# A change to a kernel

A Trainium2 kernel in raw Bass. Each change is traced through the code before it is run; then its result is given, and at the end why.

## The inputs

From the reference program:

~~~python
kernel_name = 'mk_seq_postln_d2_jaxref_r8_9fad40'
~~~

The reference program's inputs, by name, type and shape:

~~~text
L0_attn_x: float32 [32, 256, 128]
L0_attn_Wq: float32 [128, 128]
L0_attn_Wk: float32 [128, 128]
L0_attn_Wv: float32 [128, 128]
L0_attn_Wp: float32 [128, 128]
L0_attn_bp: float32 [128]
L0_attn_rel_embed: float32 [256, 128]
L0_ffn_router_w: float32 [128, 14]
L0_ffn_rms_w: float32 [14, 128]
L0_ffn_w1: float32 [14, 128, 256]
L0_ffn_w2: float32 [14, 256, 128]
L0_ffn_rms_w_s: float32 [2, 128]
L0_ffn_w1_s: float32 [2, 128, 256]
L0_ffn_w2_s: float32 [2, 256, 128]
L1_attn_ln1_g: float32 [128]
L1_attn_ln1_b: float32 [128]
L1_attn_Wk: float32 [128, 128]
L1_attn_Wv: float32 [128, 128]
L1_attn_Wr: float32 [128, 128]
L1_attn_Wo: float32 [128, 128]
L1_attn_time_decay: float32 [128]
L1_attn_time_first: float32 [128]
L1_attn_mix_k: float32 [128]
L1_attn_mix_v: float32 [128]
L1_attn_mix_r: float32 [128]
L1_attn_ln2_g: float32 [128]
L1_attn_ln2_b: float32 [128]
L1_attn_Wfk: float32 [128, 512]
L1_attn_Wfv: float32 [512, 128]
L1_attn_Wfr: float32 [128, 128]
L1_ffn_ln1_w: float32 [128]
L1_ffn_ln1_b: float32 [128]
L1_ffn_in_proj_w: float32 [384, 128]
L1_ffn_in_proj_b: float32 [384]
L1_ffn_out_proj_w: float32 [128, 128]
L1_ffn_out_proj_b: float32 [128]
L1_ffn_ln2_w: float32 [128]
L1_ffn_ln2_b: float32 [128]
L1_ffn_router_w: float32 [8, 128]
L1_ffn_w1: float32 [8, 128, 256]
L1_ffn_w2: float32 [8, 256, 128]
~~~

## The kernel

This version passes the check below. Parts that the changes do not touch are left out, as marked.

~~~python
from contextlib import ExitStack
import concourse.bass as bass
from concourse import mybir
ALU = mybir.AluOpType
ACT = mybir.ActivationFunctionType
AX = mybir.AxisListType
F32 = mybir.dt.float32
BF16 = mybir.dt.bfloat16
I32 = mybir.dt.int32
P = 128
B, T, D = 32, 256, 128
TOK = B * T
BLK = T // P
NPG = P // B
NT = TOK // P
NH, HD = 16, 8
# ... lines 17 to 24 left out
def scope(nc, ctx, tag):
    def sb(name, shape, dt=F32):
        return ctx.enter_context(nc.sbuf_tensor(f"{tag}_{name}", shape, dt))
    def psum(name):
        return ctx.enter_context(nc.psum_tensor(f"{tag}_{name}", [P, 512], F32))
# ... lines 30 to 48 left out
    return sb, psum, sem
class Core:
    def __init__(self, nc, ctx, a):
# ... lines 52 to 54 left out
        self.ident = sb("ident", [P, P])
# ... lines 56 to 64 left out
        self.vector_passed, self.pool_passed, self.sync_passed = (
            ctx.enter_context(nc.semaphore(x)) for x in ("vector_passed", "pool_passed", "sync_passed"))
# ... lines 67 to 72 left out
def setup(nc, c):
    with ExitStack() as ctx:
        sb, psum, sem = scope(nc, ctx, "setup")
# ... lines 76 to 79 left out
        def _(pool):
            nc.gpsimd.memset(c.ident[:, :], 0.0).then_inc(filled, 1)
# ... lines 82 to 95 left out
class Heads:
    SLOTS, AHEAD, RAWS, MV, STORES = 3, 9, 3, 32, 4
    def __init__(self, nc, ctx):
        sb, psum, sem = scope(nc, ctx, "heads")
# ... lines 100 to 131 left out
def project_heads(nc, c, heads):
# ... lines 133 to 135 left out
    with ExitStack() as ctx:
        sb, psum, sem = scope(nc, ctx, "project")
# ... lines 138 to 216 left out
        def _(act):
# ... lines 218 to 229 left out
            for i in range(PARTS // 2):
                for u in range(2):
                    for j in range(PART):
# ... lines 233 to 235 left out
                        nc.scalar.copy(qk[j][:, :], qk_bank[j % 2][:, :]).then_inc(qk_out, 1)
# ... lines 237 to 256 left out
def wait_past(eng, sem, value):
    if not isinstance(value, int) or value > 0:
        eng.wait_ge(sem, value)
def attend_relative(nc, c, heads_in):
# ... lines 261 to 266 left out
    LAG, RING = 4, 8
# ... lines 268 to 273 left out
    with ExitStack() as ctx:
        sb, psum, sem = scope(nc, ctx, "attend")
# ... lines 276 to 285 left out
        s_bank, t_bank, o_bank = [psum(f"score_bank{j}") for j in range(3)], [psum(f"turn_bank{j}") for j in range(2)], psum("out_bank")
        consts_in, x_in = sem("consts_in"), sem("x_in")
        qk_made, summed, first_centred, centred, turned, exped, pv_done = (
            sem(n) for n in ("qk_made", "summed", "first_centred", "centred", "turned", "exped", "pv_done"))
# ... lines 290 to 341 left out
        def _(pe):
# ... lines 343 to 367 left out
            def bank_free(t, what):
                at = order.index(what)
                if t == 0:
                    wait_past(pe, exped, what - LAG)
# ... lines 372 to 380 left out
                if isinstance(before, int):
                    wait_past(pe, exped, NH * now + before - LAG + 1)
                else:
                    pe.wait_ge(drained, extra_no(now, before))
            def turn(t, h):
                bank_free(t, h)
                n = NH * t + h - LAG
                pe.wait_ge(first_centred, n + 1)
                pe.wait_ge(centred, n + 1)
                bank = bank_of(h)
                for j in range(3):
                    mm = nc.tensor.transpose(bank[:, j * P:(j + 1) * P], score[:, (h - LAG) % RING, j * P:(j + 1) * P], c.ident[:, :])
                mm.then_inc(turned, 1)
            def extra(t, what):
                bank_free(t, what)
                bank = bank_of(what)
                if what == "heads":
                    pe.wait_ge(drained, extra_no(t, "outs1"))
                    for j in range(BLK):
                        mm = nc.tensor.transpose(bank[:, j * P:(j + 1) * P], heads[:, j, :, :].rearrange("p h d -> p (h d)"),
                                                 c.ident[:, :])
# ... lines 402 to 407 left out
                else:
                    half = int(what[-1])
                    pe.wait_ge(outs_ready, 2 * (t - 1) + half + 1)
                    for k in range(FOLD * BLK):
                        q, j = k // BLK, k % BLK
                        mm = nc.tensor.transpose(bank[:, k * P:(k + 1) * P], outs[:, FOLD * half + q, j * P:(j + 1) * P], c.ident[:, :])
                mm.then_inc(extra_made, 1)
            def mix(t, s, v):
# ... lines 416 to 424 left out
                for g in range(QUAD):
                    m = QUAD * quad + g
                    nc.tensor.matmul(o_bank[MV * g:MV * (g + 1), lo:lo + T], now[:, 0, m, :], prob_t[:, m % RING, 0:T],
                                     start=True, stop=False)
                for g in range(QUAD):
                    m = QUAD * quad + g
                    mm = nc.tensor.matmul(o_bank[MV * g:MV * (g + 1), lo + P:lo + T], now[:, 1, m, :], prob_t[:, m % RING, T:W],
                                          start=False, stop=True)
                mm.then_inc(pv_done, 1)
            def batch(t):
                v = t % 3
                first, last = t == 0, t == B
                for s in range(STEPS):
# ... lines 438 to 446 left out
                    if not (first and h < LAG) and not (last and h >= LAG):
                        turn(t, h)
                        turn(t, h + 1)
# ... lines 450 to 457 left out
        def _(act):
            def move_relative(no, ring, half):
                act.wait_ge(rel_made, no + 1)
                nc.scalar.copy(raw[:, ring, 2 * half:2 * half + 2, :], r_bank[:, :, 0:W]).then_inc(rel_moved, 1)
            def exponents(t, h):
                n = NH * t + h - LAG
                act.wait_ge(turned, n + 1)
                wait_past(act, pv_done, NQ * t + h // QUAD - 1 - 1)
                nc.scalar.activation(prob_t[:, (h - LAG) % RING, :], bank_of(h)[:, 0:W], ACT.Exp).then_inc(exped, 1)
            def centre(t, h):
                act.wait_ge(summed, NH * t + h + 1)
                nc.scalar.activation(score[:, h % RING, 0:P], score[:, h % RING, 0:P], ACT.Identity,
                                     bias=extreme[:, h % RING, 0:1], scale=-1.0).then_inc(first_centred, 1)
            def outputs_out(t, half):
# ... lines 472 to 474 left out
                nc.scalar.copy(outs[:, 2 * half:2 * half + 2, :].rearrange("p q t -> p (q t)"), o_bank[:, :]
                               ).then_inc(outs_ready, 1)
            def batch(t):
                first, last = t == 0, t == B
                for s in range(STEPS):
# ... lines 480 to 492 left out
                    if not (first and h < LAG) and not (last and h >= LAG):
# ... lines 494 to 500 left out
        def _(dve):
            def sum_scores(t, h, v):
# ... lines 503 to 505 left out
                wait_past(dve, turned, n - RING + 1)
                bank, row = s_bank[(v + h) % 3], h % RING
                nc.vector.tensor_tensor_reduce(
                    score[:, row, 0:P], bank[:, 0:P], rel[:, quad, h % QUAD, 0:P],
                    -SM_SCALE, 3.0e38, ALU.add, ALU.min, extreme[:, row, 0:1])
                nc.vector.tensor_tensor_reduce(
                    score[:, row, P:W], bank[:, P:W], rel[:, quad, h % QUAD, P:W],
                    SM_SCALE, -3.0e38, ALU.add, ALU.max, extreme[:, row, 1:2]).then_inc(summed, 1)
            def centre(t, h):
                dve.wait_ge(summed, NH * t + h + 1)
                nc.vector.tensor_scalar(score[:, h % RING, P:W], score[:, h % RING, P:W], extreme[:, h % RING, 1:2], None,
# ... lines 517 to 589 left out
        def _(pool):
            def take_values(t, v):
                wait_past(pool, pv_done, NQ * (t - 2))
                for k in range(BLK):
                    copy = nc.gpsimd.tensor_copy(v_now[v][:, k, :, 0:HD + 1], values[:, BLK * t + k, :, :])
                copy.then_inc(v_ready, 1)
# ... lines 596 to 625 left out
TOPK = 2
# ... lines 627 to 631 left out
GROUPS, TAKEN, LOADED = 2, 8, 4
# ... lines 633 to 635 left out
NPAIR = PAIRED * (PAIRED - 1) // 2
PAIR_STEPS = (TOK + NPAIR * (P - 1)) // P
ROW = 2 * D + 2
NOWHERE = 65536.0
FETCHED, HELD = 16, 24
# ... lines 641 to 651 left out
class Choice:
    def __init__(self, nc, ctx, name):
        self.slots = ctx.enter_context(nc.sbuf_tensor(f"{name}_slots", [P, NT * TOPK], I32))
        self.gates = ctx.enter_context(nc.sbuf_tensor(f"{name}_gates", [P, NT, TOPK], F32))
class Experts:
# ... lines 657 to 664 left out
    def prepare_choice(self, nc, ctx, choice):
# ... lines 666 to 668 left out
        self.slots, self.gates = choice.slots, choice.gates
# ... lines 670 to 674 left out
class Pairs:
    def __init__(self, nc, ctx):
        sb = lambda what, shape, dt=F32: ctx.enter_context(nc.sbuf_tensor(f"pair_{what}", shape, dt))
        self.take, self.put = sb("take", [P, PAIR_STEPS], I32), sb("put", [P, PAIR_STEPS], I32)
        self.table = sb("table", [1, -(-2 * PAIR_STEPS // LOADED) * LOADED], I32)
class Shared:
    def __init__(self, nc, kept, ctx, c, ex):
# ... lines 682 to 686 left out
        self.hid = [sb(f"hid{u}", [P, 4, T]) for u in range(2)]
        self.acc = [sb(f"acc{u}", [P, BLK * D]) for u in range(2)]
        self.weights_in, self.scaled, self.made, self.ready, self.acc_done, self.acc_out, self.added = (
            sem(x) for x in ("weights_in", "scaled", "made", "ready", "acc_done", "acc_out", "added"))
    def use(self, banks):
        self.hid_bank, self.acc_bank = banks[0:2], banks[2]
        self.acc_apart = True
    def use_two(self, banks):
        self.hid_bank, self.acc_bank = banks, banks[0]
        self.acc_apart = False
    def hidden(self, pe, t):
        if not self.acc_apart:
            wait_past(pe, self.acc_out, t)
        for k in range(4):
            if k % 2 == 0:
                wait_past(pe, self.ready, 2 * (t - 1) + k // 2 + 1)
            mm = self.nc.tensor.matmul(self.hid_bank[k // 2][:, k % 2 * T:(k % 2 + 1) * T],
                                       self.w1[:, k // 2, k % 2 * P:(k % 2 + 1) * P], self.zt[:, t * T:(t + 1) * T], start=True, stop=True)
            if k % 2:
                mm.then_inc(self.made, 1)
    def output(self, pe, t):
        pe.wait_ge(self.ready, 2 * t + 2)
        wait_past(pe, self.acc_out, t)
        for j in range(BLK):
            for k in range(4):
                mm = self.nc.tensor.matmul(self.acc_bank[:, j * D:(j + 1) * D], self.hid[t % 2][:, k, j * P:(j + 1) * P],
                                           self.w2[:, k, :], start=k == 0, stop=k == 3)
        mm.then_inc(self.acc_done, 1)
    def activate(self, act, t):
        wait_past(act, self.acc_done, t - 1)
        for b in range(2):
            act.wait_ge(self.made, 2 * t + b + 1)
            self.nc.scalar.activation(self.hid[t % 2][:, 2 * b:2 * b + 2, :].rearrange("p k t -> p (k t)"), self.hid_bank[b][:, :],
                                      ACT.Silu).then_inc(self.ready, 1)
    def keep_sum(self, act, t):
        act.wait_ge(self.acc_done, t + 1)
        wait_past(act, self.added, t - 1)
        self.nc.scalar.copy(self.acc[t % 2][:, :], self.acc_bank[:, 0:BLK * D]).then_inc(self.acc_out, 1)
    def add(self, pool, t):
        rows = self.c.rows[:, BLK * t:BLK * (t + 1), :].rearrange("p j d -> p (j d)")
        pool.wait_ge(self.acc_out, t + 1)
        self.nc.gpsimd.tensor_tensor(rows, rows, self.acc[t % 2][:, :], ALU.add).then_inc(self.added, 1)
def send_to_experts(nc, c, ex, shared, scale, bias):
    with ExitStack() as ctx:
        sb, psum, sem = scope(nc, ctx, f"{ex.name}_gate")
# ... lines 732 to 734 left out
def score_tokens(nc, c, ex, logit, shared, scale, bias):
    a, n = c.a, ex.n
    PART = 16
    with ExitStack() as ctx:
        sb, psum, sem = scope(nc, ctx, f"{ex.name}_score")
# ... lines 740 to 743 left out
        turn_bank, logit_bank = ([psum(f"{x}{u}") for u in range(2)] for x in ("turn_bank", "logit_bank"))
        if shared:
            zt = lambda g: shared.zt[:, g * GRP * P:(g + 1) * GRP * P]
            shared.use([psum(f"shared_bank{k}") for k in range(3)])
            unread_bank = psum("unread_bank")
        else:
            kept_zt = [sb(f"zt{u}", [P, GRP * P]) for u in range(2)]
            zt = lambda g: kept_zt[g % 2][:, :]
            fold_bank = psum("fold_bank")
            hidden = psum("hidden_bias")[:, 0:2 * n].rearrange("p (e k) -> p e k", k=2)
# ... lines 754 to 757 left out
        z_ready, turned, zt_done, scored, kept = (
            sem(x) for x in ("z_ready", "turned", "zt_done", "scored", "kept"))
# ... lines 760 to 783 left out
        def _(pe):
            if shared:
                for k in range(6):
                    nc.tensor.matmul(unread_bank[:, :], c.ident[:, :], c.rows[:, 4 * k:4 * k + 4, :].rearrange("p j d -> p (j d)"),
# ... lines 788 to 793 left out
            def turn(g):
                pe.wait_ge(z_ready, g + 1)
                wait_past(pe, zt_done, g - 1)
                for j in range(GRP):
                    mm = nc.tensor.transpose(turn_bank[g % 2][:, j * P:(j + 1) * P], ex.z[:, GRP * g + j, :], c.ident[:, :])
                mm.then_inc(turned, 1)
# ... lines 800 to 806 left out
            def shared_experts(g):
# ... lines 808 to 810 left out
                if (g - FIRST) % 2 == 0:
                    shared.hidden(pe, t)
                else:
                    shared.output(pe, t)
            def bias_of_hidden():
                pe.wait_ge(experts_in, 48)
                for e in range(n):
                    for k in range(2):
                        mm = nc.tensor.matmul(hidden[:, e, k:k + 1], ex.w1[:, e, k * P:(k + 1) * P], shift[:, :],
                                              start=True, stop=True)
                mm.then_inc(multiplied, 1)
            turn(0)
            for g in range(groups):
                if g + 1 < groups:
                    turn(g + 1)
# ... lines 826 to 831 left out
        def _(act):
# ... lines 833 to 836 left out
            for g in range(groups):
                act.wait_ge(turned, g + 1)
                if not shared:
                    wait_past(act, scored, g - 1)
                nc.scalar.copy(zt(g), turn_bank[g % 2][:, :]).then_inc(zt_done, 1)
                if shared and g > FIRST:
                    t = (g - 1 - FIRST) // 2
                    if (g - 1 - FIRST) % 2 == 0:
                        shared.activate(act, t)
                    else:
                        shared.keep_sum(act, t)
                if g == groups - 2 and bias is not None:
                    act.wait_ge(multiplied, 1)
                    nc.scalar.copy(ex.w1[:, :, H2:], hidden[:, :, :]).then_inc(hidden_kept, 1)
# ... lines 851 to 911 left out
def choose_experts(nc, c, ex, logit, shared):
    n = ex.n
    names = ("peak", "centred", "total", "recip", "gate", "g0", "is0", "score0", "best0", "first0", "rest",
# ... lines 915 to 918 left out
    with ExitStack() as ctx:
        sb, psum, sem = scope(nc, ctx, f"{ex.name}_choose")
        earlier_f, earlier, every = sb("earlier_f", [P, P]), sb("earlier", [P, P], BF16), sb("every", [P, P], BF16)
        rank_i, rank_f = sb("rank_int", [P, n], I32), sb("rank", [P, n])
        tile_i, tile_f = sb("tile_int", [1, GROUPS, ex.group_steps], I32), sb("tile_no", [1, GROUPS, ex.group_steps])
        peak, total, recip = (sb(x, [P, NT]) for x in ("peak", "total", "recip"))
# ... lines 925 to 940 left out
        COLS, S = PART * TOPK, ex.group_steps
# ... lines 942 to 947 left out
        rank_bank, tile_bank = ([psum(f"{x}{u}") for u in range(2)] for x in ("rank_bank", "tile_bank"))
        token_bank = tile_bank[0]
        if shared:
            shared.use([psum(f"shared_bank{k}") for k in range(3)])
            unread_bank = psum("unread_bank")
# ... lines 953 to 970 left out
        def _(act):
            act.wait_ge(vector_did, vec(0, "centred"))
            nc.scalar.activation(e_x[:, :, :], centred[:, :, :], ACT.Exp).then_inc(exped, 1)
            if shared:
                for t in range(SCORED, EARLY):
                    shared.activate(act, t)
# ... lines 977 to 980 left out
        def _(pe):
            def shared_experts(t):
                if shared:
                    shared.hidden(pe, t)
# ... lines 985 to 997 left out
            for k in range(3):
                nc.tensor.matmul(unread_bank[:, :], c.ident[:, :], ones[:, :, :, :].rearrange("p g e j -> p (g e j)")[:, 0:512], start=True, stop=True)
# ... lines 1000 to 1012 left out
        def _(dve):
# ... lines 1014 to 1027 left out
            nc.vector.tensor_reduce(total[:, :], e_x[:, :, :], AX.X, ALU.add).then_inc(vector_did, 1)
            did("total")
            nc.vector.reciprocal(recip[:, :], total[:, :]).then_inc(vector_did, 1)
# ... lines 1031 to 1131 left out
            for k in range(TOPK):
                if shared:
                    nc.vector.tensor_tensor(ex.gates[:, :, k], top[:, k, :], gate_inv[:, :], ALU.mult)
                else:
                    nc.vector.tensor_copy(ex.gates[:, :, k], top[:, k, :])
# ... lines 1137 to 1149 left out
def route(nc, c, ex, shared):
    a = c.a
    S, CH, RING, DEEP = ex.group_steps, 4, 8, 3
# ... lines 1153 to 1155 left out
    with ExitStack() as ctx:
        sb, psum, sem = scope(nc, ctx, f"{ex.name}_route")
        at_low, at_token = ([sb(f"{x}{u}", [P, w]) for u in range(2)] for x, w in (("at_low", P), ("at_token", S)))
        valued, inverse_made, listed = sem("valued"), sem("inverse_made"), sem("listed")
        rows_sb, y = sb("rows_sb", [P, TAKEN, D]), sb("y", [P, 2, CH, D])
        w1_now = [sb(f"w1_now{r}", [P, H2 + 2]) for r in range(RING)]
        rows_t, hid = ([sb(f"{x}{u}", shape) for u in range(DEEP)] for x, shape in (("rows_t", [P, P]), ("hid", [P, 2, P])))
        banks = [psum(f"bank{k}") for k in range(8)]
        hid_bank, token_bank = banks[0:2], banks[2]
        turn_bank, y_bank = banks[3:4], banks[4:6]
        TURNS, YS = len(turn_bank), len(y_bank)
        taken = c.indirect[f"{ex.name}_taken"]
        rows_out = [sem(f"rows_out{r}") for r in range(2)]
        w1_in = [sem(f"w1_in{r}") for r in range(RING)]
        turned, rows_ready, hid_made, hid_ready, y_made, y_ready = (
            sem(x) for x in ("turned", "rows_ready", "hid_made", "hid_ready", "y_made", "y_ready"))
        shared.use_two(banks[6:8])
        every = STEPS // (B - EARLY)
        late = {every * k + j: (t, what) for k, t in enumerate(range(EARLY, B)) for j, what in ((2, "hidden"), (5, "output"))}
# ... lines 1175 to 1180 left out
        def _(pool):
            pool.wait_ge(c.tokens_out[ex.name], 16 * 4)
            for s in range(STEPS):
                if s == S:
                    pool.wait_ge(listed, 1)
                wait_past(pool, turned, s - TAKEN + 1)
                nc.gpsimd.indirect_dma_start(rows_sb[:, s % TAKEN, :], None, c.tokens,
# ... lines 1188 to 1190 left out
        def _(sp):
            for s in range(STEPS):
                if s % LOADED == 0:
                    experts = experts_of(mybir.EngineType.SP, s)
                if s >= RING:
                    sp.wait_ge(hid_made, s - RING + 1)
                sp.dma_start(w1_now[s % RING][:, :], flat(ex.w1[:, bass.ds(experts[s % LOADED], 1), :])).then_inc(w1_in[s % RING], 16)
            for r in range(RING):
                sp.wait_ge(w1_in[r], 16 * len(range(r, STEPS, RING)))
# ... lines 1200 to 1202 left out
        def _(pe):
            def turn(s):
                pe.wait_ge(taken[s % TAKEN], 16 * (s // TAKEN + 1))
                wait_past(pe, rows_ready, s - TURNS + 1)
                nc.tensor.transpose(turn_bank[s % TURNS][:, 0:P], rows_sb[:, s % TAKEN, :], c.ident[:, :]
                                    ).then_inc(turned, 1)
            def hidden(s):
                u, r = s % 2, s % RING
                pe.wait_ge(w1_in[r], 16 * (s // RING + 1))
                pe.wait_ge(rows_ready, s + 1)
                wait_past(pe, hid_ready, s - 1)
                for k in range(2):
                    mm = nc.tensor.matmul(hid_bank[u][:, k * P:(k + 1) * P], w1_now[r][:, k * P:(k + 1) * P],
                                          rows_t[s % DEEP][:, :], start=True, stop=True)
                mm.then_inc(hid_made, 1)
            def output(s, e):
                pe.wait_ge(hid_ready, s + 1)
                wait_past(pe, y_ready, s - YS + 1)
                for k in range(2):
                    w = flat(ex.w2[:, bass.ds(e, 1), k * D:(k + 1) * D])
                    mm = nc.tensor.matmul(y_bank[s % YS][:, 0:D], hid[s % DEEP][:, k, :], w, start=k == 0, stop=k == 1)
# ... lines 1224 to 1228 left out
            turn(0)
            turn(1)
            hidden(0)
            turn(2)
            hidden(1)
            for s in range(STEPS):
                if s % LOADED == 0:
                    experts = experts_of(mybir.EngineType.PE, s)
                if s + 3 < STEPS:
                    turn(s + 3)
                if s + 2 < STEPS:
                    hidden(s + 2)
# ... lines 1241 to 1243 left out
                if s in late:
                    t, what = late[s]
                    if what == "hidden":
                        shared.hidden(pe, t)
# ... lines 1248 to 1250 left out
        def _(act):
# ... lines 1252 to 1256 left out
            def rows_transposed(s):
                act.wait_ge(turned, s + 1)
                if s >= DEEP:
                    act.wait_ge(hid_made, s - DEEP + 1)
                nc.scalar.copy(rows_t[s % DEEP][:, :], turn_bank[s % TURNS][:, 0:P]).then_inc(rows_ready, 1)
            def activate(s):
                u = s % 2
                act.wait_ge(hid_made, s + 1)
                if s >= DEEP:
                    act.wait_ge(y_made, s - DEEP + 1)
                src = hid_bank[u][:, 0:2 * P].rearrange("p (k t) -> p k t", k=2)
                nc.scalar.activation(hid[s % DEEP][:, :, :], src, ACT.Silu).then_inc(hid_ready, 1)
            rows_transposed(0)
            rows_transposed(1)
            activate(0)
            rows_transposed(2)
            activate(1)
            for s in range(STEPS):
                if s + 3 < STEPS:
                    rows_transposed(s + 3)
                if s + 2 < STEPS:
                    activate(s + 2)
                if s % CH == 1 and s > CH:
                    store(s // CH - 1)
                if s in late and late[s][1] == "hidden":
                    shared.activate(act, late[s][0])
# ... lines 1283 to 1285 left out
        def _(dve):
# ... lines 1287 to 1290 left out
            def output(s):
# ... lines 1292 to 1295 left out
                nc.vector.tensor_copy(y[:, q % 2, s % CH, :], y_bank[s % YS][:, 0:D]).then_inc(y_ready, 1)
# ... lines 1297 to 1314 left out
def choose_pairs(nc, c, ex, pairs, logit, groups):
    n, S = ex.n, PAIR_STEPS
# ... lines 1317 to 1319 left out
    names = ("peak", "centred", "total", "recip", "gate", "g0", "is0", "score0", "best0", "first0", "rest",
# ... lines 1321 to 1326 left out
    with ExitStack() as ctx:
        sb, psum, sem = scope(nc, ctx, "pairs")
# ... lines 1329 to 1338 left out
        peak, total, recip = (sb(x, [P, NT]) for x in ("peak", "total", "recip"))
# ... lines 1340 to 1358 left out
        total_bank, token_bank, table_bank, unread_bank = (psum(x) for x in ("total_bank", "token_bank", "table_bank", "unread_bank"))
# ... lines 1360 to 1383 left out
        def _(act):
# ... lines 1385 to 1387 left out
            nc.scalar.copy(lows[:, :, :], bcast(low_i[:, :], COLS)).then_inc(spread, 1)
            nc.scalar.copy(steps[:, :, :], bcast(step_i[:, :], COLS)).then_inc(spread, 1)
            nc.scalar.copy(batch_no[:, :], batch_i[:, :]).then_inc(spread, 1)
            act.wait_ge(vector_did, vec(0, "chosen"))
            nc.scalar.copy(firsts[:, :, :], chosen[:, :, :]).then_inc(copied, 1)
# ... lines 1393 to 1406 left out
        def _(pe):
# ... lines 1408 to 1423 left out
            for k in range(2):
                mm = nc.tensor.matmul(table_bank[0:1, k * P:(k + 1) * P], experts[:, k:k + 1], c.ident[:, :], start=True, stop=True)
            mm.then_inc(tabled, 1)
        @block.vector
        def _(dve):
# ... lines 1429 to 1434 left out
            nc.vector.tensor_reduce(total[:, :], e_x[:, :, :], AX.X, ALU.add).then_inc(vector_did, 1)
# ... lines 1436 to 1438 left out
            did("total")
            nc.vector.reciprocal(recip[:, :], total[:, :]).then_inc(vector_did, 1)
# ... lines 1441 to 1542 left out
            nc.vector.tensor_reduce(larger_less[:, :], at_least[:, :], AX.X, ALU.add).then_inc(vector_did, 1)
            did("larger_less")
            nc.vector.scalar_tensor_tensor(out=triangle[:, :], in0=larger_less[:, :], scalar=1.0, in1=larger_less[:, :],
                                           op0=ALU.add, op1=ALU.mult).then_inc(vector_did, 1)
            did("triangle")
            nc.vector.scalar_tensor_tensor(out=rest_no[:, :], in0=triangle[:, :], scalar=-0.5, in1=passed[:, :],
                                           op0=ALU.mult, op1=ALU.add).then_inc(vector_did, 1)
            nc.vector.tensor_scalar(experts[:, 0:1], larger_less[:, :], -1.0, float(n - 2), ALU.mult, ALU.add).then_inc(vector_did, 1)
            did("rest_no")
            nc.vector.tensor_scalar(experts[:, 1:2], rest_no[:, :], -1.0, float(n - 1), ALU.mult, ALU.add).then_inc(vector_did, 1)
            dve.wait_ge(inverted, PARTS)
            nc.vector.tensor_copy(numbers[:, :], token_bank[:, 0:S]).then_inc(vector_did, 1)
            did("part_number")
            nc.vector.tensor_tensor(numbers[:, :], numbers[:, :], token_bank[:, S:2 * S], ALU.add).then_inc(vector_did, 1)
            did("number")
            nc.vector.tensor_scalar(pairs.take[:, :], numbers[:, :], -1.0, 0.0, ALU.add, ALU.max)
            nc.vector.tensor_scalar(empty[:, :], numbers[:, :], 0.5, NOWHERE, ALU.is_lt, ALU.mult).then_inc(vector_did, 1)
            did("empty")
            nc.vector.scalar_tensor_tensor(out=pairs.put[:, :], in0=empty[:, :], scalar=-1.0, in1=numbers[:, :],
                                           op0=ALU.add, op1=ALU.add)
            dve.wait_ge(tabled, 1)
            table = pairs.table[:, 0:2 * S].rearrange("p (s k) -> p s k", k=2)
            nc.vector.memset(pairs.table[:, 2 * S:], 0)
# ... lines 1566 to 1572 stand in the diff
    with ExitStack() as ctx:
        sb, psum, sem = scope(nc, ctx, "duo")
        rows_sb, sum1 = sb("rows_sb", [P, FETCHED, ROW]), sb("sum1", [P, D])
        w1_now = [sb(f"w1_now{r}", [P, H2 + 2]) for r in range(RING)]
        rows_t, hid = ([sb(f"{x}{u}", shape) for u in range(DEEP)] for x, shape in (("rows_t", [P, P]), ("hid", [P, 4, P])))
# ... lines 1578 to 1584 stand in the diff
            sem(x) for x in ("turned", "rows_ready", "hid_made", "hid_ready", "y_made"))
        eps_set, half_added, added, stats_done, moments_done, rooted, inverted, kept = (
            sem(x) for x in ("eps_set", "half_added", "added", "stats_done", "moments_done", "rooted", "inverted", "kept"))
        block = ctx.enter_context(nc.Block())
        def experts_of(engine, s):
            return nc.values_load_multi_w_load_instructions(
                pairs.table[0:1, 2 * s:2 * s + LOADED], [engine], min_val=0, max_val=ex.n - 1,
                skip_runtime_bounds_check_because="the choice counts the pairs passed and takes the minimum with the last one")[1]
        @block.gpsimd
        def _(pool):
            pool.wait_ge(c.tokens_out[ex.name], 16 * 4 * NPG)
            pool.wait_ge(c.gates_out, 16 * 4 * NPG)
            def gather(s):
                wait_past(pool, turned, s - FETCHED + 1)
                wait_past(pool, added, s - FETCHED + 1)
                nc.gpsimd.indirect_dma_start(rows_sb[:, s % FETCHED, :], None, c.pair_rows,
                                             bass.IndirectOffsetOnAxis(pairs.take[:, s:s + 1], 0)).then_inc(fetched[s % FETCHED], 16)
            def scatter(s):
                pool.wait_ge(kept, s + 1)
                nc.gpsimd.indirect_dma_start(rows_out, bass.IndirectOffsetOnAxis(pairs.put[:, s:s + 1], 0), total[:, s % HELD, :], None,
                                             bounds_check=TOK - 1, oob_is_err=False).then_inc(scattered[s % HELD], 16)
            for s in range(-LEAD, S + LAG):
                if 0 <= s + LEAD < S:
                    gather(s + LEAD)
                if 0 <= s - LAG:
                    scatter(s - LAG)
            for u in range(HELD):
                pool.wait_ge(scattered[u], 16 * len(range(u, S, HELD)))
        @block.sync
        def _(sp):
            for s in range(S):
                if 2 * s % LOADED == 0:
                    experts = experts_of(mybir.EngineType.SP, s)
                for j in range(2):
                    r = (2 * s + j) % RING
                    wait_past(sp, hid_ready, s - RING // 2 + 1)
                    sp.dma_start(w1_now[r][:, :], flat(ex.w1[:, bass.ds(experts[2 * s % LOADED + j], 1), :])).then_inc(w1_in[r], 16)
        @block.tensor
# ... lines 1623 to 1638 stand in the diff
                pe.wait_ge(hid_ready, s + 1)
                wait_past(pe, added, s - 2)
                for j in range(2):
                    for k in range(2):
                        w = flat(ex.w2[:, bass.ds(experts[j], 1), k * D:(k + 1) * D])
# ... lines 1644 to 1661 stand in the diff
        def _(act):
# ... lines 1663 to 1676 stand in the diff
                lo, count = BATCH * k % HELD, ends[k] - BATCH * k
                act.wait_ge(eps_set, 1)
# ... lines 1679 to 1694 stand in the diff
        @block.vector
        def _(dve):
            def add_outputs(s):
                row, done = s % FETCHED, s % HELD
                gates = rows_sb[:, row, 2 * D:]
                dve.wait_ge(y_made, s + 1)
                dve.wait_ge(fetched[row], 16 * (s // FETCHED + 1))
                wait_past(dve, added, s)
                nc.vector.scalar_tensor_tensor(out=sum1[:, :], in0=y_bank[s % 3][:, 0:D], scalar=gates[:, 0:1], in1=rows_sb[:, row, D:2 * D],
                                               op0=ALU.mult, op1=ALU.add).then_inc(half_added, 1)
                dve.wait_ge(half_added, s + 1)
                if s >= HELD:
                    dve.wait_ge(scattered[done], 16 * (s // HELD))
                nc.vector.scalar_tensor_tensor(out=total[:, done, :], in0=y_bank[s % 3][:, D:2 * D], scalar=gates[:, 1:2], in1=sum1[:, :],
                                               op0=ALU.mult, op1=ALU.add).then_inc(added, 1)
            def spread(s):
                dve.wait_ge(added, s + 1)
                wait_past(dve, moments_done, s)
                nc.vector.bn_stats(stats[:, :], total[:, s % HELD, :]).then_inc(stats_done, 1)
            def aggregate(s):
                dve.wait_ge(stats_done, s + 1)
                nc.vector.bn_aggr(moments[:, s % HELD, :], stats[:, :]).then_inc(moments_done, 1)
            def invert(k):
                lo, count = BATCH * k % HELD, ends[k] - BATCH * k
                dve.wait_ge(rooted, k + 1)
                nc.vector.reciprocal(rstd[:, lo:lo + count], std[:, lo:lo + count]).then_inc(inverted, 1)
            def keep(s):
                if s % BATCH == 0:
                    invert(batch_of(s))
                dve.wait_ge(inverted, batch_of(s) + 1)
                at = s % HELD
                nc.vector.tensor_scalar(total[:, at, :], total[:, at, :], moments[:, at, 0:1], rstd[:, at:at + 1],
                                        ALU.subtract, ALU.mult).then_inc(kept, 1)
            nc.vector.memset(eps[:, :], LN_EPS).then_inc(eps_set, 1)
            for s in range(S + LAG):
                if s < S:
                    add_outputs(s)
                if s >= LAG:
                    keep(s - LAG)
# ... lines 1734 to 1736 left out
def load_columns(sp, a, names, dst, done):
    for k, name in enumerate(names):
        sp.dma_start(dst[:, k:k + 1], a[name]).then_inc(done, 16)
class BatchConstants:
    HB, LOADS = 4, 16 * 6
    def __init__(self, nc, ctx):
        self.nc = nc
        sb, psum, sem = scope(nc, ctx, "fixed")
# ... lines 1745 to 1778 left out
def recur(nc, c, choice, groups, fixed):
# ... lines 1780 to 1782 left out
    DEEP, SUMS, GOT, LEAD = 4, 4, 4, 3
    with ExitStack() as ctx:
        sb, psum, sem = scope(nc, ctx, "recur")
# ... lines 1786 to 1793 left out
        e_k, half_tanh, gated, both = ([sb(f"{x}{u}", [P, T]) for u in range(2)] for x in ("e_k", "half_tanh", "gated", "both"))
# ... lines 1795 to 1797 left out
        x1, fresh = ([sb(f"{x}{u}", [P, BLK, w]) for u in range(DEEP)] for x, w in (("x1_", D), ("fresh", D + 1)))
        got, sum1 = [sb(f"got{r}", [P, BLK * TOPK, D]) for r in range(GOT)], sb("sum1", [P, BLK, D])
        total = [sb(f"total{u}", [P, BLK, D]) for u in range(SUMS)]
# ... lines 1801 to 1805 left out
        turn_bank, turn2_bank, gate_bank, out_bank = (psum(x) for x in ("turn_bank", "turn2_bank", "gate_bank", "out_bank"))
        kv_bank, key_bank = ([psum(f"{x}{u}") for u in range(2)] for x in ("kv_bank", "key_bank"))
        loaded, decayed, folded, zero_set = sem("loaded"), sem("decayed"), sem("folded"), sem("zero_set")
        z_ready, turned, xn_ready, made, exped, tanhed, o_made = (
            sem(x) for x in ("z_ready", "turned", "xn_ready", "made", "exped", "tanhed", "o_made"))
# ... lines 1811 to 1820 left out
        stored, regrouped = [sem(f"stored{u}") for u in range(DEEP)], sem("regrouped")
# ... lines 1822 to 1824 left out
        turns = range(-LEAD, B + 8)
# ... lines 1826 to 1830 left out
        def _(sp):
# ... lines 1832 to 1838 left out
            def regroup(t):
                sp.wait_ge(stored[t % DEEP], 16 * (t // DEEP + 1))
                sp.dma_start(groups[t::B, :, 0:D + 1], c.x3[t].rearrange("(g n) d -> n g d", n=NPG)).then_inc(regrouped, 16)
            for t in range(B):
                sp.wait_ge(kept, t + 1)
                sp.wait_ge(rest_done, t + 1)
                sp.dma_start(c.x3[t].rearrange("(j p) d -> p j d", p=P), fresh[t % DEEP][:, :, :]).then_inc(stored[t % DEEP], 16)
# ... lines 1846 to 1852 left out
        def _(pe):
            pe.wait_ge(folded, 4)
            def turn(t):
                pe.wait_ge(z_ready, t + 1)
                wait_past(pe, xn_ready, t)
                for j in range(BLK):
                    mm = nc.tensor.transpose(turn_bank[:, j * P:(j + 1) * P], z[t % 2][:, j, :], c.ident[:, :])
                mm.then_inc(turned, 1)
# ... lines 1861 to 1880 left out
            def turn_second(t):
                pe.wait_ge(z2_ready, t + 1)
                wait_past(pe, yn_ready, t)
                for j in range(BLK):
                    mm = nc.tensor.transpose(turn2_bank[:, j * P:(j + 1) * P], z2[t % 2][:, j, :], c.ident[:, :])
# ... lines 1886 to 1912 left out
            for i in turns:
# ... lines 1914 to 1919 left out
                if live(i):
                    turn(i)
# ... lines 1922 to 1928 left out
        def _(act):
# ... lines 1930 to 1934 left out
            def normalise(src, out, turn, root, shift, done):
                for j in range(BLK):
                    e = nc.scalar.activation(out[:, j, 0:D], src[:, j, :], ACT.Identity, bias=shifts[turn % 2][:, shift, j:j + 1],
                                             scale=roots[turn % 2][:, root, j:j + 1])
                e.then_inc(done, 1)
# ... lines 1940 to 1945 left out
            def normalise_first(t):
                act.wait_ge(shifted, scales_made(t - 1))
                wait_past(act, turned, t - 1)
# ... lines 1949 to 1952 left out
            def normalise_second(t):
                act.wait_ge(shifted, scales_made(t + 2))
                wait_past(act, turned2, t - 1)
                normalise(x1[t % DEEP], z2[t % 2], t + 2, 1, 1, z2_ready)
# ... lines 1957 to 1980 left out
            def affine(t):
                act.wait_ge(turned, t + 1)
                wait_past(act, made, 3 * t - 3)
                nc.scalar.activation(xn[t % 2][:, 1:], turn_bank[:, 0:T], ACT.Identity, bias=cols[:, 4:5], scale=cols[:, 3:4]
                                     ).then_inc(xn_ready, 1)
            def normalise_third(t):
                act.wait_ge(shifted, scales_made(t + 6))
                if t >= DEEP:
                    act.wait_ge(stored[t % DEEP], 16 * (t // DEEP))
                normalise(total[t % SUMS], fresh[t % DEEP], t + 6, 2, 2, kept)
# ... lines 1991 to 2018 left out
        def _(dve):
# ... lines 2020 to 2024 left out
            def first_sum(t):
                dve.wait_ge(gathered[t % GOT], 16 * BLK * TOPK * (t // GOT + 1))
                wait_past(dve, summed, t)
                for j in range(BLK):
                    at = BLK * t + j
                    s = nc.vector.scalar_tensor_tensor(out=sum1[:, j, :], in0=got[t % GOT][:, TOPK * j, :],
                                                       scalar=choice.gates[:, at, 0:1], in1=c.rows[:, at, :],
                                                       op0=ALU.mult, op1=ALU.add)
                s.then_inc(half_summed, 1)
            def second_sum(t):
                dve.wait_ge(half_summed, t + 1)
                for j in range(BLK):
                    at = BLK * t + j
                    s = nc.vector.scalar_tensor_tensor(out=c.rows[:, at, :], in0=got[t % GOT][:, TOPK * j + 1, :],
                                                       scalar=choice.gates[:, at, 1:2], in1=sum1[:, j, :],
# ... lines 2040 to 2045 left out
            def aggregate(k, t, turn):
                dve.wait_ge(stats_done[k], t + 1)
                for j in range(BLK):
                    s = nc.vector.bn_aggr(moments[turn % 2][:, k, j, :], stats[k][:, j, :])
                s.then_inc(moments_done, 1)
            def shift(turn):
                u, t = turn % 2, turn - 6
                dve.wait_ge(rooted, scales_made(turn))
# ... lines 2054 to 2057 left out
                if live(t):
                    if t >= DEEP:
                        dve.wait_ge(stored[t % DEEP], 16 * (t // DEEP))
                    wait_past(dve, rest_done, t)
                    nc.vector.tensor_tensor(ratio2[:, :], roots[u][:, 2, :], roots[u][:, 4, :], ALU.mult).then_inc(ratio2_done, 1)
            def keep_scale(turn):
                u, t = turn % 2, turn - 6
                dve.wait_ge(ratio2_done, t + 1)
                nc.vector.tensor_tensor(fresh[t % DEEP][:, :, D], ratio2[:, :], bases[u][:, 2, :], ALU.mult).then_inc(rest_done, 1)
# ... lines 2067 to 2080 left out
            def add_output(t):
                dve.wait_ge(o_made, t + 1)
                dve.wait_ge(row_ready, t + 1)
                wait_past(dve, z2_ready, t - DEEP + 1)
                nc.vector.tensor_tensor(x1[t % DEEP][:, :, :].rearrange("p j d -> p (j d)"),
# ... lines 2086 to 2108 left out
            def add_second(t):
                dve.wait_ge(gated2_done, t + 1)
                dve.wait_ge(doubled, t + 1)
                sums = total[t % SUMS][:, :, :].rearrange("p j d -> p (j d)")
                nc.vector.tensor_tensor(sums, sums, gated2[:, :], ALU.add).then_inc(totalled, 1)
            def double(t):
                wait_past(dve, kept, t - SUMS + 1)
                nc.vector.tensor_tensor(total[t % SUMS][:, :, :], x1[t % DEEP][:, :, :], c.rows[:, BLK * t:BLK * (t + 1), :],
# ... lines 2117 to 2129 left out
            for i in turns:
# ... lines 2131 to 2148 left out
                if live(i - 2):
                    dve.wait_ge(x1_done, i - 1)
                    spread(1, i - 2, x1[(i - 2) % DEEP])
# ... lines 2152 to 2169 left out
                if live(i - 5):
                    dve.wait_ge(totalled, i - 4)
                    spread(2, i - 5, total[(i - 5) % SUMS])
        @block.gpsimd
        def _(pool):
# ... lines 2175 to 2199 left out
            for i in turns:
                ahead = i + LEAD
# ... lines 2202 to 2213 left out
def attend_batches(nc, c, groups, fixed, ex, logit, scale, bias):
    a = c.a
    HB = fixed.HB
# ... lines 2217 to 2220 left out
    with ExitStack() as ctx:
        sb, psum, sem = scope(nc, ctx, "batch")
# ... lines 2223 to 2237 left out
        peak, total = sb("peak", [P, NPG * HB]), sb("total", [P, NPG * HB])
# ... lines 2239 to 2243 left out
        turn_bank, q_bank, k_bank, v_bank, s_bank, p_bank, o_bank, x_bank = (
            psum(x) for x in ("turn_bank", "q_bank", "k_bank", "v_bank", "s_bank", "p_bank", "o_bank", "x_bank"))
# ... lines 2246 to 2260 left out
        z_ready, turned, hn_ready, q_made, k_made, q_ready, k_ready = (
            sem(x) for x in ("z_ready", "turned", "hn_ready", "q_made", "k_made", "q_ready", "k_ready"))
# ... lines 2263 to 2376 left out
        def _(pe):
# ... lines 2378 to 2381 left out
            def turn_rows(q):
# ... lines 2383 to 2385 left out
                for j in range(SLOTS):
                    mm = nc.tensor.transpose(positions(turn_bank, j), ex.z[:, SLOTS * q + j, :], c.ident[:, :])
# ... lines 2388 to 2405 left out
            def turn(f):
                pe.wait_ge(z_ready, f + 1)
                if f >= 5:
                    pe.wait_ge(rows_moved, f - 4)
                for s in range(SLOTS):
                    mm = nc.tensor.transpose(positions(turn_bank, s), z[:, s, :], c.ident[:, :])
                mm.then_inc(turned, 1)
# ... lines 2413 to 2431 left out
            def turn_probs(g, u):
# ... lines 2433 to 2435 left out
                for n in range(NPG):
                    mm = nc.tensor.transpose(p_bank[:, n * P:(n + 1) * P], flat_p[:, n * P:(n + 1) * P], c.ident[:, :])
# ... lines 2438 to 2458 left out
            def step(f, v, first=False, last=False):
                for s in range(SLOTS):
# ... lines 2461 to 2468 left out
                    if not last:
                        if s == 0:
                            turn(f + 1)
# ... lines 2472 to 2480 left out
            turn(0)
# ... lines 2482 to 2501 left out
        def _(act):
            act.wait_ge(loaded, loads)
            act.wait_ge(folded, 3)
            def prepare(f):
                wait_past(act, turned, f)
# ... lines 2507 to 2510 left out
            def affine(f, v):
                act.wait_ge(turned, f + 1)
                nc.scalar.activation(hn[v][:, :], turn_bank[:, :], ACT.Identity, bias=cols[:, 1:2], scale=cols[:, 0:1]
# ... lines 2514 to 2521 left out
            def probs_out(g):
                act.wait_ge(p_turned, g + 1)
                act.wait_ge(o_made, g)
                nc.scalar.copy(prob_t[:, :], p_bank[:, :]).then_inc(p_out, 1)
# ... lines 2526 to 2528 left out
            def outputs_out(g):
                act.wait_ge(o_made, g + 1)
                wait_past(act, x_made, g - 1)
                for b in range(HB):
                    at = slice(P // HB * b, P // HB * (b + 1))
                    x = nc.scalar.copy(out_t[g % 2][at, :, :], o_bank[at, :].rearrange("p (n h s) -> p n h s", n=NPG, h=HB)[:, :, b, :])
                x.then_inc(o_out, 1)
            def values_out(f):
                act.wait_ge(v_made, f + 1)
                wait_past(act, v_stored, 16 * f)
                nc.scalar.copy(v_rows[:, :, :].rearrange("p g d -> p (g d)"), v_bank[:, :]).then_inc(v_out, 1)
            def move_rows(q):
                act.wait_ge(rows_turned, q + 1)
                wait_past(act, scored, q)
                nc.scalar.copy(zt[:, :], turn_bank[:, :]).then_inc(rows_moved, 1)
# ... lines 2544 to 2581 left out
        def _(dve):
# ... lines 2583 to 2585 left out
            nc.vector.tensor_copy(ident_bf[:, :], c.ident[:, :])
# ... lines 2587 to 2598 left out
            def sums(g, u):
                dve.wait_ge(exped, g + 1)
                nc.vector.tensor_reduce(total[:, :], e_x[u][:, :, :], AX.X, ALU.add).then_inc(totalled, 1)
                dve.wait_ge(totalled, g + 1)
                nc.vector.reciprocal(recip[u][:, :], total[:, :]).then_inc(recip_done, 1)
# ... lines 2604 to 2741 left out
~~~

## The check

Each version is built for the chip and then run in the instruction-level simulator with its race detector on. The run must end, and the outputs must be finite and agree with the reference within bounds. A version can fail by a data race, a semaphore race, a deadlock, NaN or inf, wrong values, a read of memory that it has not written, or a refusal by the build. The simulator fills memory that was never written with NaN and refuses most reads of bytes that still belong to an earlier tile. The race detector takes semaphore waits and drains, with what follows from them, as order. Queue order serves between TensorE's matmuls and transposes, except in the row-tile case below; on another engine it does not order a compute instruction's write after an earlier compute instruction's read, whatever the distance. It also counts as data races, when nothing orders them, two engines on one PSUM bank and 32-partition quadrant, reads included; two matmuls from different row tiles of one tiling mode into one bank and quadrant; and two Pool instructions in which different Q7 cores both read or both write the same 16 partitions, the cores being counted from each operand's start partition. A wait on an engine's compute instruction covers its earlier compute instructions. Most reads of SBUF or PSUM bytes last written under another tensor's name are refused, padding included.

## Change 1, to the kernel above

~~~diff
--- before.py
+++ after.py
@@ -1566,7 +1566,8 @@
             for k in range(2):
                 nc.vector.tensor_copy(table[:, :, k], table_bank[0:1, k * P:k * P + S])
 def route_pairs(nc, c, ex, pairs, out):
-    S, BATCH, RING, DEEP, LEAD, LAG = PAIR_STEPS, 8, 12, 3, 14, 10
+    S, BATCH, RING, DEEP, LEAD, LAG = PAIR_STEPS, 8, 16, 5, 14, 10
+    TURNED, HIDDEN = 5, 3
     batch_of = lambda s: s // BATCH
     ends = [min(BATCH * (k + 1), S) for k in range(-(-S // BATCH))]
     rows_out = out.rearrange("s t d -> (s t) d")
@@ -1578,7 +1579,8 @@
         total, moments = sb("total", [P, HELD, D]), sb("moments", [P, HELD, 2])
         stats, eps = sb("stats", [P, 6]), sb("eps", [P, 1])
         std, rstd = sb("std", [P, HELD]), sb("rstd", [P, HELD])
-        turn_bank, hid_bank, y_bank = ([psum(f"{x}{u}") for u in range(k)] for x, k in (("turn_bank", 2), ("hid_bank", 3), ("y_bank", 3)))
+        turn_bank = psum("turn_bank").rearrange("p (u c) -> p u c", c=P)
+        hid_bank, y_bank = ([psum(f"{x}{u}") for u in range(k)] for x, k in (("hid_bank", 4), ("y_bank", 3)))
         fetched, scattered = c.indirect["moe1_taken"], c.indirect["moe1_scattered"]
         w1_in = [sem(f"w1_in{r}") for r in range(RING)]
         turned, rows_ready, hid_made, hid_ready, y_made = (
@@ -1623,16 +1625,16 @@
         def _(pe):
             def turn(s):
                 pe.wait_ge(fetched[s % FETCHED], 16 * (s // FETCHED + 1))
-                wait_past(pe, rows_ready, s - 1)
-                nc.tensor.transpose(turn_bank[s % 2][:, 0:P], rows_sb[:, s % FETCHED, 0:D], c.ident[:, :]).then_inc(turned, 1)
+                wait_past(pe, rows_ready, s - 3)
+                nc.tensor.transpose(turn_bank[:, s % 4, :], rows_sb[:, s % FETCHED, 0:D], c.ident[:, :]).then_inc(turned, 1)
             def hidden(s):
                 pe.wait_ge(rows_ready, s + 1)
-                wait_past(pe, hid_ready, s - 2)
+                wait_past(pe, hid_ready, s - 3)
                 for j in range(2):
                     r = (2 * s + j) % RING
                     pe.wait_ge(w1_in[r], 16 * ((2 * s + j) // RING + 1))
                     for k in range(2):
-                        mm = nc.tensor.matmul(hid_bank[s % 3][:, (2 * j + k) * P:(2 * j + k + 1) * P], w1_now[r][:, k * P:(k + 1) * P],
+                        mm = nc.tensor.matmul(hid_bank[s % 4][:, (2 * j + k) * P:(2 * j + k + 1) * P], w1_now[r][:, k * P:(k + 1) * P],
                                               rows_t[s % DEEP][:, :], start=True, stop=True)
                 mm.then_inc(hid_made, 1)
             def output(s, experts):
@@ -1644,18 +1646,17 @@
                         mm = nc.tensor.matmul(y_bank[s % 3][:, j * D:(j + 1) * D], hid[s % DEEP][:, 2 * j + k, :], w,
                                               start=k == 0, stop=k == 1)
                 mm.then_inc(y_made, 1)
-            turn(0)
-            turn(1)
-            hidden(0)
-            turn(2)
-            hidden(1)
+            for s in range(TURNED):
+                turn(s)
+            for s in range(HIDDEN):
+                hidden(s)
             for s in range(S):
                 if 2 * s % LOADED == 0:
                     experts = experts_of(mybir.EngineType.PE, s)
-                if s + 3 < S:
-                    turn(s + 3)
-                if s + 2 < S:
-                    hidden(s + 2)
+                if s + TURNED < S:
+                    turn(s + TURNED)
+                if s + HIDDEN < S:
+                    hidden(s + HIDDEN)
                 at = 2 * s % LOADED
                 output(s, experts[at:at + 2])
         @block.scalar
@@ -1663,14 +1664,14 @@
             def rows_transposed(s):
                 act.wait_ge(turned, s + 1)
                 wait_past(act, hid_made, s - DEEP + 1)
-                nc.scalar.copy(rows_t[s % DEEP][:, :], turn_bank[s % 2][:, 0:P]).then_inc(rows_ready, 1)
+                nc.scalar.copy(rows_t[s % DEEP][:, :], turn_bank[:, s % 4, :]).then_inc(rows_ready, 1)
             def activate(s):
                 act.wait_ge(hid_made, s + 1)
                 wait_past(act, y_made, s - DEEP + 1)
                 for j in range(2):
                     r = (2 * s + j) % RING
                     for k in range(2):
-                        x = nc.scalar.activation(hid[s % DEEP][:, 2 * j + k, :], hid_bank[s % 3][:, (2 * j + k) * P:(2 * j + k + 1) * P],
+                        x = nc.scalar.activation(hid[s % DEEP][:, 2 * j + k, :], hid_bank[s % 4][:, (2 * j + k) * P:(2 * j + k + 1) * P],
                                                  ACT.Gelu, bias=w1_now[r][:, H2 + k:H2 + k + 1])
                 x.then_inc(hid_ready, 1)
             def root(k):
@@ -1679,16 +1680,15 @@
                 act.wait_ge(moments_done, ends[k])
                 wait_past(act, inverted, k - HELD // BATCH + 1)
                 nc.scalar.activation(std[:, lo:lo + count], moments[:, lo:lo + count, 1], ACT.Sqrt, bias=eps[:, 0:1]).then_inc(rooted, 1)
-            rows_transposed(0)
-            rows_transposed(1)
-            activate(0)
-            rows_transposed(2)
-            activate(1)
+            for s in range(TURNED):
+                rows_transposed(s)
+            for s in range(HIDDEN):
+                activate(s)
             for s in range(S):
-                if s + 3 < S:
-                    rows_transposed(s + 3)
-                if s + 2 < S:
-                    activate(s + 2)
+                if s + TURNED < S:
+                    rows_transposed(s + TURNED)
+                if s + HIDDEN < S:
+                    activate(s + HIDDEN)
                 if s - 1 in ends:
                     root(batch_of(s - 2))
             root(len(ends) - 1)
~~~

### Trace

1. The hunks in order.
 - Constants: RING 12→16, DEEP 3→5, new TURNED=5 and HIDDEN=3. This touches `w1_now`, `w1_in`, `rows_t` and `hid`.
 - PSUM: two `turn_bank` tensors become one bank viewed as [P, 4, 128]. `hid_bank` goes 3→4, `y_bank` stays 3.
 - PE `turn`: wait `rows_ready` s-1→s-3, output slot `s % 4` of the single bank.
 - PE `hidden`: wait `hid_ready` s-2→s-3, bank `s % 4`.
 - PE prologue and loop: five turns, three hiddens, then turn(s+5), hidden(s+3), output(s).
 - ACT: `rows_transposed` reads slot `s % 4`, `activate` reads `hid_bank[s % 4]`, and the prologue and loop follow the same distances.

2. Space. PSUM before: 2+3+3 = 8 banks; after: 1+4+3 = 8. Each `psum()` is [P, 512] F32 = 2 KiB, one bank, so all 8 are taken and none is exceeded. SBUF growth is four more `w1_now`, two more `rows_t` (512 B each) and two more `hid` (2048 B each). The `H2` line and several other tensors are left out, so no total can be formed. Four more `w1_in` semaphores are added; the total in use is not printed either.

3. The view. 512 columns split with c=128 give u=4; `turn_bank[:, s % 4, :]` is [128, 128] fp32, 512 B, inside one bank and at a multiple of 512 B. As a transpose output and as an ACT source it is a legal shape. The partition dimension stays dim 0.

4. `w1_now` with RING 16. SP at step s fills slots (2s)%16 and (2s+1)%16 after `wait_past(sp, hid_ready, s - RING // 2 + 1)`, i.e. s-7. At s=8, slots 0 and 1 are refilled after hid_ready>=1, so activate(0), which reads the bias column last, has ended; hidden(0) ended before it through hid_made. PE waits `w1_in[r]` at 16*((2s+j)//16+1): for s=8, 32. That matches the second load on slot 0. Closed.

5. `rows_t` and `hid` with DEEP 5. rows_transposed(5) overwrites rows_t[0] after `hid_made` >= 1, so hidden(0) has read it. activate(5) overwrites hid[0] after `y_made` >= 1, so output(0) has read it. Closed by the two `s - DEEP + 1` waits.

6. `hid_bank` with 4. hidden(4) writes bank 0 after `hid_ready` >= 1, meaning activate(0) has read bank 0. hidden(3) writes bank 3, first use. While activate(1) reads bank 1, hidden(4) writes bank 0: different banks. Each bank is handed over by hid_made one way and hid_ready the other. Closed.

7. Does the wider lead deadlock?
 - Prologue: turn(4) waits rows_ready>=1, which rows_transposed(0) supplies after turned>=1. rows_transposed(4) waits hid_made>=0, skipped. hidden(0..2) need rows_ready 1..3; activate(0..2) follow.
 - Loop s=0: turn(5) needs rows_ready>=2, hidden(3) needs rows_ready>=4, both from the ACT prologue. ACT rows_transposed(5) needs hid_made>=1, present.
 - Middle s=20: turn(25) needs rows_ready>=22, hidden(23) needs rows_ready>=24 and hid_ready>=20, output(20) needs hid_ready>=21 and added>=18. ACT has issued rows_transposed(24) and activate(22) by its iteration 19.
 - Gather lead: turn(25) needs gather(25), issued on Pool at its s=11, waiting added>=10 and turned>=10.
 - Root at ACT iteration e+1 waits moments_done>=e; by then PE can reach output(e-1), since rows and hidden for it were issued earlier. The hold of PE by `added` does not depend on that root until keep(e-8) on DVE, at its s=e+2, after add_outputs(e+2). PE reaches output(e+2) needing rows_ready>=e+6 for hidden(e+5), supplied at ACT iteration e.
 - At the tail the guards `s + TURNED < S` and `s + HIDDEN < S` match on both engines.
 No cycle appears.

8. `turn_bank`, byte level. turn(4) rewrites slot 0 after `wait_past(pe, rows_ready, s - 3)` = 1, so rows_transposed(0) has read slot 0. By bytes the ring of four is safe: s=9 goes to slot 1 after rows_ready>=6, which covers rows_transposed(5).

9. `turn_bank`, bank level. Are PE's write of one slot and ACT's read of another ordered? All four slots are one 2 KiB bank, and both accesses cover 128 partitions, hence all four quadrants. The Trainium skill's page on PSUM says that a TensorE write and a ScalarE read on one bank × quadrant collide even at disjoint columns, and that guarding must go by bank, not by address.
 First trips: turn(0) increments `turned` to 1. ACT passes `act.wait_ge(turned, 1)` and copies slot 0. turn(1) has `wait_past(pe, rows_ready, -2)`, which issues no wait, and only `fetched[1] >= 16`, a DMA semaphore. Gather 1 does not wait on ACT: `turned` and `added` thresholds are 1-16+1 < 0 and skipped. So turn(1)'s write to slot 1 and ACT's read of slot 0 are ordered neither way: the read waits only for turned>=1, and the write waits for nothing from ACT.
 turn(2) and turn(3) are in the same position, with thresholds -1 and 0. turn(4) waits only for copy 0 and may run beside copies 1 to 3.
 Middle trip: turn(20) waits rows_ready>=17, so rows_transposed(17), reading slot 1, may overlap its write to slot 0. hidden(18), directly ahead of it on PE, waits only as far as rows_ready>=19. rows_transposed(19), on slot 3, needs only turned>=20, already given by turn(19), so it remains unordered with turn(20).

10. Could another wait cover it? In the old code turn(s) wrote bank s%2 after rows_transposed(s-2), and copy s-1 read the other bank, so each bank had strict alternation. In the new code only rows_ready>=s before turn(s) would give that in one bank. The prologue runs turn(0) to turn(4) back to back with no such wait, and no `hidden` comes between them. Nothing closes the question: it is a PSUM bank conflict between TensorE and ScalarE.

11. Weighing. The w1, rows_t, hid and hid_bank rings close, no wait cycle is found, and the PSUM count is exactly 8. The unprinted SBUF and semaphore totals leave a small chance of a build refusal. The shared turn bank has an unordered pair from turn(1) against rows_transposed(0) and repeats through the run. The forecast is a data race reported on that bank, before any value can differ.

Verdict before the run: it fails with a data race (chance of passing: 4 in 100).

### Result

The version failed with a data race.

~~~text
PsumBankConflict: PSUM bank conflict (core 0): PE WRITE(duo_turn_bank) and the earlier Activation READ(duo_turn_bank) both use PSUM bank 0, partitions 0-31, and nothing orders them: the earlier instruction is Activation instruction #2981 and engine PE is only synchronized with Activation instructions through #2980.
Prior Instruction I-45953 : ACT TensorCopy wait:S[duo_turned]>=1 out=[dt.float32@duo_rows_t0_set:[[128, 128], [1, 128]]] in=[dt.float32@duo_turn_bank_set:[[512, 128], [1, 128]]]  update:S[duo_rows_ready]++1
Current Instruction I-41455 :  PE Matmult wait:S[moe1_taken1]>=16 out=[dt.float32@duo_turn_bank_set+128:[[512, 128], [1, 128]]] in=[dt.float32@ident_set:[[128, 128], [1, 128]], dt.float32@duo_rows_sb_set+258:[[4128, 128], [1, 128]]] start_tensor_calc=True stop_tensor_calc=True is_transpose=True tile_size=(128, 128) tile_position=(0, 0)  update:S[duo_turned]++1
~~~

## Trying a fix

Step 9 found it: `duo_turn_bank_set+128` with `moe1_taken1` is turn(1), and Activation #2981 is rows_transposed(0); PE is synchronized only through #2980. The bank needs strict alternation, so turn(s) must wait for `rows_ready` >= s. A second turn bank would cost another ring a bank.

~~~diff
--- before.py
+++ after.py
@@ -1626,5 +1626,5 @@
             def turn(s):
                 pe.wait_ge(fetched[s % FETCHED], 16 * (s // FETCHED + 1))
-                wait_past(pe, rows_ready, s - 3)
+                wait_past(pe, rows_ready, s)
                 nc.tensor.transpose(turn_bank[:, s % 4, :], rows_sb[:, s % FETCHED, 0:D], c.ident[:, :]).then_inc(turned, 1)
             def hidden(s):
~~~

turn(s) now follows copy s-1, and copy s follows turn(s) through `turned`, so the bank never has both engines. At PE's loop step s, turn(s+5) needs copy s+4, which ACT issues one iteration earlier after `hid_made` >= s, already supplied by hidden(s-1). The root waits at s-2 need outputs already issued. Space is unchanged, and the build reached simulation. The left-out tail of the vector loop is the main remaining risk. Chance of passing: 93 in 100.

The patched version passed the check.

The run confirms that one bank serves when `rows_ready` >= s; the patched version was not run on a chip. The patch cures the fault. As long as copy s is released by `turned` >= s + 1, one bank needs this wait. The try's "The bank needs strict alternation" asks more than the rule: a group of transposes followed by the group of their copies, with waits both ways, would be ordered too. The patch gives up any overlap between a transpose and a copy in that bank, so the four slots no longer buy anything, and the wait is tighter than the original s - 1. TURNED, HIDDEN and the deeper rings stay; no run tested them alone.

## Why change 1 failed

The deciding rule is in the check: two engines on one PSUM bank and 32-partition quadrant, reads included, must be ordered. The Trainium skill's PSUM page gives the same rule for hardware. Before the change, `turn_bank[s % 2]` kept neighbouring slots in separate banks, so `rows_ready` >= s - 1 was enough.

A run on a chip can be harmed too: the skill says such overlap raises `PSUM_COLLISION` and readers mostly get wrong data (not run).

The trace in hindsight. Step 9 decided it with its first trips.

Its middle trip is false. "hidden(18), directly ahead of it on PE": turn(20) and then hidden(18) are issued at loop s=15, so hidden(18) comes after. The last hidden before turn(20) is hidden(17), which waits for `rows_ready` >= 18. Hence "rows_transposed(17), reading slot 1, may overlap its write" is false too: copy 17 is covered, and copies 18 and 19 are the unordered ones.

Step 10's `rows_ready` >= s is the wait that the patched version uses, and it passed. Step 7's "No cycle appears" leans on left-out DVE lines that call spread and aggregate; the patched version, with a tighter wait, ran to the end. The first result already settled the build refusal doubt of steps 2 and 11: the program was built and simulated.

To carry over. When separate PSUM banks are merged into slots of one bank, check that each access is ordered, one way or the other, with every access by another engine to that bank in the same 32-partition quadrants, not only each write with the read of the slot being reused.
